# A change to a kernel

A Trainium2 kernel in raw Bass. Each change is traced through the code before it is run; then its result is given, and at the end why.

## The inputs

From the reference program:

~~~python
kernel_name = 'mk_xattn_ffn_d2_seqx_r4_4ac187'
~~~

The reference program's inputs, by name, type and shape:

~~~text
x: float32 [4, 1024, 256]
ctx_1024: float32 [4, 64, 256]
L0_xattn_conv_w: float32 [4, 256, 256]
L0_xattn_conv_b: float32 [256]
L0_ffn_routing_W: float32 [8, 256]
L0_ffn_expert_bias: float32 [8]
L0_ffn_sW1: float32 [256, 128]
L0_ffn_sb1: float32 [128]
L0_ffn_sW2: float32 [128, 256]
L0_ffn_sb2: float32 [256]
L0_ffn_rW1: float32 [8, 256, 128]
L0_ffn_rb1: float32 [8, 128]
L0_ffn_rW2: float32 [8, 128, 256]
L0_ffn_rb2: float32 [8, 256]
L1_xattn_Wq: float32 [256, 1024]
L1_xattn_bq: float32 [1024]
L1_xattn_Wk: float32 [256, 1024]
L1_xattn_bk: float32 [1024]
L1_xattn_Wv: float32 [256, 1024]
L1_xattn_bv: float32 [1024]
L1_xattn_Wo: float32 [1024, 256]
L1_xattn_bo: float32 [256]
L1_ffn_Wr: float32 [256, 8]
L1_ffn_W1: float32 [8, 256, 384]
L1_ffn_W2: float32 [8, 384, 256]
L1_ffn_W3: float32 [8, 256, 384]
~~~

## The kernel

This version passes the check below. Parts that the changes do not touch are left out, as marked.

~~~python
from contextlib import ExitStack
import numpy as np
import concourse.bass as bass
from concourse import mybir
F32 = mybir.dt.float32
F32R = mybir.dt.float32r
BF16 = mybir.dt.bfloat16
I32 = mybir.dt.int32
ALU = mybir.AluOpType
ACT = mybir.ActivationFunctionType
AX = mybir.AxisListType
P = 128
NB, T, D = 4, 1024, 256
DC = D // P
S = 64
TILES = NB * T // P
BT = T // P
BATCHES = ((0, 1, 2), (3,))
GROUPS = len(BATCHES)
G0 = [g[0] * BT for g in BATCHES]
GT = [len(g) * BT for g in BATCHES]
GM = max(GT)
E = 8
E9 = E + 1
H0, H1 = 128, 384
QT = 4
QN = QT * P
QUADS = TILES // QT
LG = 2
LT = TILES // LG
LQ = QUADS // LG
LS = 2 * LT + E
# ... lines 33 to 42 stand in the diff
CONV = 512
RATE = 4
# ... lines 45 to 51 stand in the diff
MAGIC = 1597463007.0
def build(nc, x, ctx_in, conv_w, conv_b, rout_w, rout_b, sw1, sb1, sw2, sb2, rw1, rb1, rw2, rb2,
          wq, bq, wk, bk, wv, bv, wo, bo, wr, w1, w2, w3, out):
    st = ExitStack()
    with st:
        st.enter_context(nc.allow_non_contiguous_dma(reason="bias columns and router weights, small"))
        def sb(name, shape, dt=F32, stack=st):
            return stack.enter_context(nc.sbuf_tensor(name, shape, dt))
        def sem(name):
            return st.enter_context(nc.semaphore(name))
        X = sb("X", [P, TILES, D])
        crow = sb("crow", [65, 2 * D + P])
        zero4 = sb("zero4", [P, XW])
        def carve(mem, at, n, pattern=None, **k):
            v = mem[:, at:at + n]
            return v.rearrange(pattern, **k) if pattern else v
# ... lines 68 to 72 left out
        cols = sb("cols", [P, COLS])
# ... lines 74 to 82 left out
        ta, tb, tc_ = (sb(n, [P, TILES * E]) for n in ("ta", "tb", "tc"))
        L = sb("L", [P, TILES, E])
        oh12 = sb("oh12", [P, 2, TILES, E])
        oh1, oh2 = oh12[:, 0, :, :], oh12[:, 1, :, :]
        wk12 = sb("wk12", [P, 2 * TILES * E])
# ... lines 88 to 90 left out
        hot2 = sb("hot2", [P, 2, TILES])
# ... lines 92 to 95 left out
        segm = sb("segm", [P, GROUPS, E * GM])
        segl = segm[:, 1, E * GT[1]:E * GT[1] + E * LT]
        thr = sb("thr", [P, GM])
        slotno = sb("slotno", [P, SM])
        te, ti, ones8 = (sb(n, [P, E]) for n in ("te", "ti", "ones8"))
        wt = [sb(f"wt{k}", [P, TILES]) for k in range(2)]
# ... lines 102 to 108 stand in the diff
        colb = sb("colb", [P, PAIRS])
# ... lines 110 to 115 stand in the diff
        s1 = ExitStack()
        N0 = sb("N0", [P, TILES, XW], stack=s1)
        wq_sb, wk_sb, wv_sb = (sb(n, [P, DC, NHEAD * DH], stack=s1)[:, :, :] for n in ("wq_sb", "wk_sb", "wv_sb"))
        wo_sb = sb("wo_sb", [P, PAIRS, D], stack=s1)[:, :, :]
        wqT = sb("wqT", [P, PAIRS, D], stack=s1)[:, :, :]
        kvbd = sb("kvbd", [P, 4, NB * P], stack=s1)
# ... lines 122 to 150 left out
        N = [None, sb("N1", [P, GT[1], XW])]
        B = sb("B", [P, 4096])
        s3 = ExitStack()
# ... lines 154 to 157 left out
        vraw = B[:, 0:2048].rearrange("p (m n) -> p m n", m=4)
        def pieces(v, k):
            v = v[k][:, :, :]
            return v.rearrange("p c (m n) -> p (c m) n", n=512) if v.shape[1] == DC else v.rearrange("p (m c) n -> p m (c n)", c=2)
        pr = [sb(f"pr{k}", [P, HK], stack=s3)[:, :] for k in range(2)]
        prh, prl = (sb(n, [P, HK], F32R, s3) for n in ("prh", "prl"))
        xn_a = [sb(f"xna{k}", [P, D], stack=s3)[:, :] for k in range(2)]
        xah, xal = ([sb(f"{n}{k}", [P, DC, P], F32R, s3) for k in range(2)] for n in ("xah", "xal"))
        N[0] = sb("N0g", [P, GT[0], XW], stack=s3)
        s3.close()
        w13l = sb("w13l", [P, DC, E, 2 * H1], F32R)
        w2_sb = sb("w2_sb", [P, HC1, E, D])
# ... lines 170 to 189 stand in the diff
            u_norm q_cs
            pre_t pre_ts wqt_p wqt_sb k_p k_sb v_p v_sb a_p vw_p st_sb st_out00 st_out01 st_out02 st_out10 st_out11 st_out12 st_out20 st_out21 st_out22 st_out30 st_out31 st_out32
            b2_in b2_hi b2_lo b2_zero sw_in rw_in
            l_sa l_sb l_sc2 l_nr l_tp l_xa l_xd l_lg l_lt l_tn l_ev l_su l_hs l_sy l_xu
            f_tp f_xt f_h f_hs f_y f_ys
            l_ga l_gb
            n_r t_p xt_a xt_d ro_p ro_sb ro_t
# ... lines 197 to 203 stand in the diff
                self.eng, self.own, self.n = eng, own, 0
            def meet(self):
                self.n += 1
                self.eng.drain()
                self.eng.sem_inc(s[self.own], 1)
# ... lines 209 to 213 left out
        def _(sp):
# ... lines 215 to 219 left out
            def memory_rows(b):
# ... lines 221 to 223 left out
                sp.dma_start(N0[:, t0 + 4:t0 + 7, 0:D],
                             x[b, CONV + S:T - S, :].rearrange("(t p) d -> p t d", p=P)).then_inc(s[f"s_in{b}"], 16)
# ... lines 226 to 269 left out
            def routed_rows(g):
# ... lines 271 to 278 left out
                first, last = LS * g, LS * g + LS
                def load(j):
                    if j >= XB:
                        sp.wait_ge(s["f_ys"], j - XB + 1)
                    sp.dma_start(fx[j % XB], XS[j * P:j * P + P, :]).then_inc(s[f"xs_in{j % XB}"], 16)
                for j in range(first, first + AHEAD):
                    load(j)
                for j in range(first, last):
                    if j + AHEAD < last:
                        load(j + AHEAD)
                    sp.wait_ge(s["f_ys"], j + 1)
                    sp.dma_start(YL[g][(j - first) * P:(j - first + 1) * P, :], fy[j % YB]).then_inc(s[f"ys_out{j % YB}"], 16)
# ... lines 291 to 338 stand in the diff
                        sp.wait_ge(s["av_ld"], 8)
                    else:
# ... lines 341 to 346 stand in the diff
                        if i == 2:
                            sp.wait_ge(s["a_xu"], TILES)
                        c, e = i // 2, E // 2 * (i % 2)
                        for half, w in enumerate((w1, w3)):
                            sp.dma_start(w13l[:, c, e:e + E // 2, half * H1:half * H1 + H1].bitcast(F32),
                                         w[e:e + E // 2, c * P:c * P + P, :].rearrange("e p h -> p e h")).then_inc(s[f"w_in{i}"], 16)
                    sp.wait_ge(s["sc2"], 16 * GT[0])
                    for c in range(HC1):
# ... lines 355 to 362 stand in the diff
            po.memset(ones[:, :], 1.0)
            po.memset(sh1[:, :], 0.0)
            po.drain()
            po.affine_select(out=ident[:, :], in_=ident[:, :], compare_op=ALU.not_equal, fill=1.0,
                             base=0, pattern=[[-1, P]], channel_multiplier=1)
            po.drain()
            po.sem_inc(s["consts"], 1)
# ... lines 370 to 379 left out
            po.affine_select(out=sel, in_=sel, compare_op=ALU.not_equal, fill=1.0,
                             base=P - S // RATE, pattern=[[-(S // RATE), NB], [-1, P]], channel_multiplier=1)
# ... lines 382 to 384 left out
            po.sem_inc(s["consts"], 1)
# ... lines 386 to 389 left out
            po.sem_inc(s["b2_zero"], 1)
# ... lines 391 to 397 left out
            po.memset(N0[:, :, D:XW], 0.0)
            po.memset(upper[:, :], 0.0)
            po.memset(ones_b[:, :], 1.0)
            po.memset(ones8[:, :], 1.0)
            po.memset(segm[:, :, :], 1.0)
# ... lines 403 to 408 stand in the diff
            po.drain()
            for g in range(GROUPS):
                po.memset(segm[:, g, 0:E * GT[g]].rearrange("p (e t) -> p e t", e=E)[:, :, 0:1], 0.0)
            po.memset(segl.rearrange("p (e t) -> p e t", e=E)[:, :, 0:1], 0.0)
            po.affine_select(out=upper[:, :], in_=upper[:, :], compare_op=ALU.is_ge, fill=1.0,
                             base=0, pattern=[[-1, P]], channel_multiplier=1)
            po.drain()
            po.sem_inc(s["consts"], 1)
# ... lines 417 to 424 left out
            def send_rows(g):
                po.wait_ge(s[f"zeroed{g}"], 16 * (1, PAIRS)[g])
                po.wait_ge(s["rout"], g + 1)
                half = LT // 2
# ... lines 429 to 431 left out
                for t, done in parts:
                    po.wait_ge(s[done], 16 * half * (g + 1))
# ... lines 434 to 436 left out
            def collect(b, k, t0, t1):
                if k:
                    po.wait_ge(s["l_ga"], 16 * BT * (b + 1))
                    if b:
                        po.wait_ge(s["l_gb"], 16 * BT * b)
                for t in range(t0, t1):
                    po.indirect_dma_start(
                        X[:, t, :], None, YL[b // 2], bass.IndirectOffsetOnAxis(ap=slot_y[k][:, t:t + 1], axis=0),
                        compute_op=ALU.add).then_inc(s["l_gb" if k else "l_ga"], 16)
            def routed_done(g):
                po.wait_ge(s["l_xu"], LQ * (g + 1))
                for b in range(YB):
                    po.wait_ge(s[f"ys_out{b}"], 16 * LS * (g + 1) // YB)
            for g in range(LG):
                send_rows(g)
            routed_done(0)
            for b in range(2):
# ... lines 454 to 461 stand in the diff
                raw, high, low = ((araw, Ah, Al), (vraw, Vh, Vl))[v]
                po.tensor_tensor(pieces(low, k)[:, m, :], raw[:, m, :], pieces(high, k)[:, m, :].bitcast(F32),
                                 ALU.subtract).then_inc(s["av_l"], 1)
            def scale(n):
                v = pr[n % 2].rearrange("p (h n) -> p h n", n=S)
                po.wait_ge(s["a_sm"], n + 1)
                po.tensor_tensor(v, v, sm[n % 2][:, :].rearrange("p (a b) -> p a b", b=1).to_broadcast([P, NHEAD, S]),
                                 ALU.mult).then_inc(s["a_pn"], 1)
            def scatter(g, k, t0, t1):
                for t in range(G0[g] + t0, G0[g] + t1):
                    po.indirect_dma_start(
                        XS, bass.IndirectOffsetOnAxis(ap=slot[k][:, t:t + 1], axis=0),
                        N[g][:, t - G0[g], :], None).then_inc(s[f"sc{k + 1}"], 16)
            def second(g):
# ... lines 476 to 498 stand in the diff
                for r in range(BT):
                    scale(b * BT + r)
# ... lines 501 to 504 left out
                    for _ in range(1 if 2 <= r < 6 else 3):
                        if late:
# ... lines 507 to 512 stand in the diff
            for r in range(BT):
                scale(G0[1] + r)
                if r < half:
                    scatter(0, 0, ahead + step * r, ahead + step * r + step)
# ... lines 517 to 521 left out
            for i in range(3):
                po.wait_ge(s["w_hi"], i + 1)
                low, high = (v[:, i // 2, E // 2 * (i % 2):E // 2 * (i % 2) + E // 2, :] for v in (w13l, w13h))
                po.tensor_tensor(low, low.bitcast(F32), high.bitcast(F32), ALU.subtract).then_inc(s["w_lop"], 1)
            po.wait_ge(s["sc2"], 16 * GT[0])
            po.wait_ge(s["rout"], LG + 2)
# ... lines 528 to 536 stand in the diff
            def mm(o, l, r, start, stop):
                return nc.tensor.matmul(o, l, r, start=start, stop=stop)
            pe.wait_ge(s["consts"], 1)
# ... lines 540 to 553 left out
            pe.wait_ge(s["consts"], 2)
# ... lines 555 to 683 left out
            def routed(g):
                first, last_ = LS * g, LS * g + LS
                def xpose(j):
                    pe.wait_ge(s[f"xs_in{j % XB}"], 16 * (j // XB + 1))
                    if j >= 2:
                        pe.wait_ge(s["f_xt"], j - 1)
                    for c in range(DC):
                        last = nc.tensor.transpose(bank[j % 2][:, c * P:c * P + P], fx[j % XB][:, c * P:c * P + P], ident[:, :])
                    last.then_inc(s["f_tp"], 1)
                def up(j):
                    pe.wait_ge(s["f_xt"], j + 1)
                    if j >= 2:
                        pe.wait_ge(s["f_hs"], j - 1)
                    for c in range(DC):
                        last = mm(bank[2 + j % 2][:, 0:P], fw1[j % 2][:, c * P:c * P + P], fxT[j % 2][:, c, :], c == 0, c == DC - 1)
                    last.then_inc(s["f_h"], 1)
                def down(j):
                    ex = pe.value_load(eid[0:1, j:j + 1], min_val=0, max_val=E - 1)
                    pe.wait_ge(s["f_hs"], j + 1)
                    if j >= 2:
                        pe.wait_ge(s["f_ys"], j - 1)
                    o = bank[(7, 5)[j % 2]][:, 0:D]
                    mm(o, fh[j % 2], rw2_sb[:, bass.ds(ex, 1), :].rearrange("p a n -> p (a n)"), True, False)
                    mm(o, ones_r, b2p[:, bass.ds(ex, 1), :].rearrange("p a n -> p (a n)"), False, True).then_inc(s["f_y"], 1)
# ... lines 708 to 738 left out
            def router(g):
                k0, quads, cols = G0[g] // QT, GT[g] // QT, E * GT[g]
# ... lines 741 to 775 left out
            def experts():
                def xpose(j, b, b4, early=False):
                    pe.wait_ge(s[f"xs_in{b4}"], (j - b4) * 4 + (16 + XS0))
                    if not early:
                        pe.wait_ge(s["e_xl"], j)
                    for c in range(DC):
                        last = nc.tensor.transpose(bank[0][:, c * P:c * P + P], xs[b4][:, c * P:c * P + P], ident[:, :])
                    last.then_inc(s["e_tp"], 1)
                def up(j, b, early=False):
# ... lines 785 to 795 left out
                def hpose(j, b, early=False):
                    pe.wait_ge(s["e_hg"], j + 1)
                    if not early:
                        pe.wait_ge(s["e_ht"], j - 1)
                    for c in range(HC1):
                        last = nc.tensor.transpose(bank[6 + b][:, c * P:c * P + P], hs[b][:, c * P:c * P + P], ident[:, :])
                    last.then_inc(s["e_htp"], 1)
                def down(j, b, early=False):
                    ex = pe.value_load(eid[0:1, bass.ds(j, 1)], min_val=0, max_val=E - 1)
                    pe.wait_ge(s["e_ht"], j + 1)
                    if not early:
                        pe.wait_ge(s["e_ys"], j)
                    for c in range(HC1):
                        last = mm(bank[1][:, 0:D], hT[b][:, c, :], w2_sb[:, c, bass.ds(ex, 1), :].rearrange("p a n -> p (a n)"),
                                  c == 0, c == HC1 - 1)
                    last.then_inc(s["e_y"], 1)
# ... lines 812 to 816 left out
                up(1, 1, True)
                hpose(0, 0, True)
                xpose(2, 0, 2)
                up(2, 0)
                hpose(1, 1, True)
# ... lines 822 to 842 stand in the diff
                    if not first:
                        pe.wait_ge(s["a_xl"], n)
                    for c in range(DC):
                        last = nc.tensor.transpose(bank[6][:, c * P:c * P + P], xn_a[b][:, c * P:c * P + P], ident[:, :])
                    last.then_inc(s["a_tp"], 1)
                def logits(n, b, k, early):
# ... lines 849 to 851 left out
                    for h in range(2):
                        cols = slice(512 * h, 512 * h + 512)
# ... lines 854 to 889 left out
                for b_ in BATCHES[g]:
                    k, first = b_ % 2, b_ * BT
# ... lines 892 to 934 left out
        def _(ac):
# ... lines 936 to 1017 left out
            def shared(g):
                def silu(q):
                    ac.wait_ge(s["l_su"], q + 1)
                    if q >= 2:
                        ac.wait_ge(s["l_sy"], q - 1)
                    act(hsh[q % 2], bank[2 + q % 2], ACT.Silu, bias=b1c[:, E:E9]).then_inc(s["l_hs"], 1)
# ... lines 1024 to 1038 left out
            def routed(g):
                first, last_ = LS * g, LS * g + LS
                def silu(j):
                    ac.wait_ge(s["f_h"], j + 1)
                    if j >= 2:
                        ac.wait_ge(s["f_y"], j - 1)
                    act(fh[j % 2], bank[2 + j % 2][:, 0:P], ACT.Silu, bias=fw1[j % 2][:, W1 - 1:W1]).then_inc(s["f_hs"], 1)
                def scale(j):
                    ac.wait_ge(s["f_y"], j + 1)
                    if j >= YB:
                        ac.wait_ge(s[f"ys_out{j % YB}"], 16 * (j // YB))
                    act(fy[j % YB], bank[(7, 5)[j % 2]][:, 0:D], ACT.Copy, scale=fx[j % XB][:, D:D + 1]).then_inc(s["f_ys"], 1)
# ... lines 1051 to 1123 left out
            def experts():
                def xcopy(j, b, b4, early=False, fresh=False):
                    ac.wait_ge(s["e_tp"], j + 1)
                    if not early:
                        ac.wait_ge(s["e_g"], j - 1)
                    if not fresh:
                        ac.wait_ge(s["e_ys"], j - 3)
                    act(wcol[:, b4:b4 + 1], xs[b4][:, D:D + 1], ACT.Copy)
                    act(xTh[b][:, :, :], bank[0][:, 0:D].rearrange("p (c n) -> p c n", c=DC), ACT.Copy).then_inc(s["e_xt"], 1)
                def silu(j, b, early=False):
                    ac.wait_ge(s["e_h"], j + 1)
                    if not early:
                        ac.wait_ge(s["e_htp"], j - 1)
                    act(hs[b], bank[2 + b][:, 0:H1], ACT.Silu).then_inc(s["e_hs"], 1)
# ... lines 1138 to 1145 stand in the diff
                silu(1, 1, True)
                xcopy(2, 0, 2, False, True)
                silu(2, 0)
                xcopy(3, 1, 3, False, True)
                scale(0, 0, 0, True)
# ... lines 1151 to 1170 stand in the diff
                    if not early:
                        ac.wait_ge(s["a_lg"], n - 1)
                    act(xah[b][:, :, :], bank[6][:, 0:D].rearrange("p (c n) -> p c n", c=DC), ACT.Copy).then_inc(s["a_xh"], 1)
# ... lines 1174 to 1176 left out
                def phigh(n, first):
# ... lines 1178 to 1180 left out
                    for h in range(2):
                        act(prh[:, 512 * h:512 * h + 512], bank[4 + h], ACT.Copy).then_inc(s["a_ph"], 1)
                def split_high(k, m, v):
                    raw, high = ((araw, Ah), (vraw, Vh))[v]
                    act(pieces(high, k)[:, bass.ds(m, 1), :], raw[:, bass.ds(m, 1), :], ACT.Copy).then_inc(s["av_h"], 1)
# ... lines 1186 to 1194 left out
                def step(n, r, at, first, split=None):
                    if at >= 2:
                        phigh(n + (r - 2), first)
                    if split:
                        split_high(*split, 0)
                    if at < GT[g] - 1 and not (g and at == 0):
                        xhigh(n + (r + 1), 1 - r, first and at == 0)
                    if split:
                        split_high(*split, 1)
                    expo(n + r, r)
# ... lines 1205 to 1231 left out
        def _(ve):
            meet = Marks(ve, "bar_dve").meet
            tt, ts, stt = nc.vector.tensor_tensor, nc.vector.tensor_scalar, nc.vector.scalar_tensor_tensor
            def bc(v, n):
                return v.rearrange("p (a b) -> p a b", b=1).to_broadcast([P, v.shape[1], n])
            def rep(v, n):
                return v.rearrange("p (b a) -> p b a", b=1).to_broadcast([P, n, v.shape[1]])
# ... lines 1239 to 1366 left out
            def places(n, cols, prefix, totals, tot_, inc_, cm, heads, base, nslots, at, t0, done):
                e3 = "p (e t) -> p e t"
                ta_, tb_ = ta[:, 0:cols], tb[:, 0:cols]
# ... lines 1370 to 1373 left out
                last_t = inc_.rearrange(e3, e=E)[:, :, n - 1:n]
# ... lines 1375 to 1385 left out
                tb3 = tb_.rearrange(e3, e=E)
# ... lines 1387 to 1390 left out
                wk = wk12[:, 0:2 * cols].rearrange("p (k t e) -> p k t e", k=2, e=E)
# ... lines 1392 to 1428 left out
                ve.sem_inc(s["rout"], 1)
# ... lines 1430 to 1433 left out
            def routed(g):
# ... lines 1435 to 1438 left out
                for j in range(LS * g, LS * g + LS):
# ... lines 1440 to 1451 left out
                    if g and i >= 0 and i % 4 == 0 and i < 32:
# ... lines 1453 to 1455 left out
                        tt(pieces(low, 0)[:, m, :], raw[:, m, :], pieces(high, 0)[:, m, :].bitcast(F32), ALU.subtract).then_inc(s["av_ld"], 1)
            def routed_norm(b):
                ve.wait_ge(s["l_gb"], 16 * BT * (b + 1))
# ... lines 1459 to 1469 left out
            shared_add(LQ)
            shared_add(LQ + 1)
# ... lines 1472 to 1477 stand in the diff
                ln_finish(xstats, t0, TILES, shifted=g == 0)
                if g == 0:
                    ve.wait_ge(s["consts"], 4)
                def rows_in(k):
                    for t in range(QT * k, QT * k + QT):
# ... lines 1483 to 1492 left out
                ve.wait_ge(s["ro_t"], k0 + quads)
# ... lines 1494 to 1502 left out
                tt(M3, oh1[:, 0:n, :], oh2[:, 0:n, :], ALU.add).then_inc(s["r_m"], 1)
                w0, w1_ = wt[0][:, t0:t0 + n], wt[1][:, t0:t0 + n]
                tt(w1_, m2[:, 0:n], m1[:, 0:n], ALU.subtract).then_inc(s["spa"], 1)
                ve.wait_ge(s["spd"], LG + g + 1)
                ts(w0, w1_, 1.0, None, ALU.add)
                ve.drain()
                nc.vector.reciprocal(w0, w0)
                ve.drain()
# ... lines 1511 to 1519 stand in the diff
                    tt(low, low.bitcast(F32), high.bitcast(F32), ALU.subtract).then_inc(s["w_lod"], 1)
            def experts():
                def gate(j, b):
                    ve.wait_ge(s["e_hs"], j + 1)
                    ve.wait_ge(s["e_g"], j + 1)
                    tt(hs[b], bank[4 + b][:, 0:H1], hs[b], ALU.mult).then_inc(s["e_hg"], 1)
                def hcopy(j, b, early=False):
                    ve.wait_ge(s["e_htp"], j + 1)
# ... lines 1528 to 1563 stand in the diff
                def rows_in(n, b, early):
                    if not early:
                        ve.wait_ge(s["a_tp"], n - 1)
                    ts(xn_a[b], row(X, n), meanp[:, bass.ds(n, 1)], rstd[:, bass.ds(n, 1)], ALU.subtract, ALU.mult).then_inc(s["a_xn"], 1)
                def xlow(n, b, early):
                    ve.wait_ge(s["a_xh"], n + 1)
                    if not early:
                        ve.wait_ge(s["a_lg"], n - 1)
                    tt(xal[b][:, :, :], bank[6][:, 0:D].rearrange("p (c n) -> p c n", c=DC), xah[b][:, :, :].bitcast(F32),
                       ALU.subtract).then_inc(s["a_xl"], 1)
                def shift(n, b, early):
# ... lines 1575 to 1580 left out
                    tt(pr[b].rearrange("p (h n) -> p h n", n=S), lg, bc(mx[:, :], S), ALU.subtract).then_inc(s["a_sub"], 1)
# ... lines 1582 to 1586 left out
                def plow(n, first):
                    for h in range(2):
# ... lines 1589 to 1591 left out
                        cols = slice(512 * h, 512 * h + 512)
                        last = tt(prl[:, cols], bank[4 + h], prh[:, cols].bitcast(F32), ALU.subtract)
                    last.then_inc(s["a_pl"], 1)
                def add(n):
# ... lines 1596 to 1673 left out
~~~

## The check

Each version is built for the chip and then run in the instruction-level simulator with its race detector on. The run must end, and the outputs must be finite and agree with the reference within bounds. A version can fail by a data race, a semaphore race, a deadlock, NaN or inf, wrong values, a read of memory that it has not written, or a refusal by the build. The simulator fills memory that was never written with NaN and refuses most reads of bytes that still belong to an earlier tile. The race detector takes semaphore waits and drains, with what follows from them, as order. Queue order serves between TensorE's matmuls and transposes, except in the row-tile case below; on another engine it does not order a compute instruction's write after an earlier compute instruction's read, whatever the distance. It also counts as data races, when nothing orders them, two engines on one PSUM bank and 32-partition quadrant, reads included; two matmuls from different row tiles of one tiling mode into one bank and quadrant; and two Pool instructions in which different Q7 cores both read or both write the same 16 partitions, the cores being counted from each operand's start partition. A wait on an engine's compute instruction covers its earlier compute instructions. Most reads of SBUF or PSUM bytes last written under another tensor's name are refused, padding included.

## Change 1, to the kernel above

~~~diff
--- before.py
+++ after.py
@@ -33,10 +33,13 @@
 LA = LG * LS
 HC1 = H1 // P
 XW = 260
-SLOTS = [2 * n + E for n in GT]
-SLOT0 = [sum(SLOTS[:g]) for g in range(GROUPS)]
-SM = max(SLOTS)
-SA = sum(SLOTS)
+SA = 2 * TILES + E - 1
+FULL = 2 * GT[0] - E + 1
+OPEN = 2 * GT[0] + E
+EARLY = FULL // 4 * 4
+SM = SA
+ROWS = NB * T
+MERGE = 59
 NHEAD, DH = 16, 64
 PAIRS = NHEAD // 2
 HK = NHEAD * S
@@ -45,7 +48,7 @@
 DEEP = 3
 XB, YB = 8, 4
 AHEAD = 6
-XS0, YS0 = 16 * LA // XB, 16 * LA // YB
+XS0 = 16 * LA // XB
 EPS = 1e-5
 COLS = 3 * PAIRS + E9 + DC * E
 W1 = DC * H0 + 1
@@ -102,7 +105,9 @@
         slots, slots_y = (sb(n, [P, 2, TILES], I32) for n in ("slots", "slots_y"))
         slot, slot_y = ([v[:, k, :] for k in range(2)] for v in (slots, slots_y))
         eid_f = sb("eid_f", [P, SM])
-        eid = sb("eid", [P, SA], I32)
+        eid = sb("eid", [P, LA], I32)
+        e_f, left, first_open = (sb(n, [P, E]) for n in ("e_f", "left", "first_open"))
+        opened = sb("opened", [P, 2])
         mx = sb("mx", [P, NHEAD])
         sm = [sb(f"sm{k}", [P, NHEAD]) for k in range(2)]
         xstats = sb("xstats", [P, TILES, 6])
@@ -110,6 +115,9 @@
         meanp = sb("meanp", [P, TILES])
         warm = sb("warm", [P, 8])
         minus = sb("minus", [P, 1])
+        sy = ExitStack()
+        ym = sb("ym", [P, 2, 2, QT, D], stack=sy)
+        sy.close()
         araw = sb("araw", [P, 4, HK // 2])
         small_raw = araw[0:COLS, 0, 0:P]
         Cx = araw[:, 2:4, :].rearrange("p a (b n) -> p (a b) n", n=D)
@@ -170,20 +178,21 @@
         w13h = sb("w13h", [P, DC, E, 2 * H1], F32R)
         xs = [carve(B, XW * k, XW) for k in range(4)]
         xTh, xTl = ([sb(f"{n}{k}", [P, DC, P], F32R) for k in range(2)] for n in ("xTh", "xTl"))
-        hs = [carve(B, 1552 + H1 * k, H1) for k in range(2)]
-        hT = [carve(B, 2320 + H1 * k, H1, "p (c n) -> p c n", c=HC1) for k in range(2)]
-        ys = [carve(B, 3088 + 256 * k, 256) for k in range(2)]
+        hs = [carve(B, 1040 + H1 * k, H1) for k in range(2)]
+        hT = [carve(B, 1808 + H1 * k, H1, "p (c n) -> p c n", c=HC1) for k in range(2)]
+        ys = [carve(B, 2576 + 256 * k, 256) for k in range(YB)]
         wcol = carve(B, 3600, 4)
+        yid = L[:, :, :].rearrange("p t e -> p (t e)").bitcast(I32)[:, 0:SA]
         xnT4 = [carve(B, 1024 * k, 1024, "p (c n) -> p c n", c=DC) for k in range(2)]
         tot = carve(B, 0, E * GM)
         inc = carve(B, 256, E * GM)
-        cmp = carve(B, 2048, SM * E)
+        cmp = carve(B, 2048, OPEN * E)
         lgT = [B[0:E, 2560 + 512 * k:3072 + 512 * k] for k in range(2)]
         psum = st.enter_context(nc.psum_tensor("psum", [P, 8, 512], F32))
         bank = [psum[:, k, :] for k in range(8)]
-        XS = nc.dram_tensor("xs_dram", [SA * P, XW], F32).ap()
+        XS = nc.dram_tensor("xs_dram", [LA * P, XW], F32).ap()
         YL = [nc.dram_tensor(f"yl_dram{g}", [LS * P, D], F32).ap() for g in range(LG)]
-        YS = [nc.dram_tensor(f"ys_dram{g}", [SLOTS[g] * P, D], F32).ap() for g in range(GROUPS)]
+        YK = nc.dram_tensor("yk_dram", [2 * ROWS + P, D], F32).ap()
         AD = nc.dram_tensor("a_dram", [NB, P, DC, HK], F32).ap()
         VD = nc.dram_tensor("vw_dram", [NB, P, PAIRS, D], F32).ap()
         names = """consts ctx_in u_in x_in0 x_in1 x_in2 x_in3 s_in0 s_in1 s_in2 s_in3 wq_in kvo_in w_in0 w_in1 w_in2 w_in3 w_hi w_lop w_lod cols_in rest_in cw_in l1_in zeroed0 zeroed1
@@ -197,7 +206,7 @@
             spa spd r_m r_pt rout sc1 sc2
             xs_in0 xs_in1 xs_in2 xs_in3 xs_in4 xs_in5 xs_in6 xs_in7 e_tp e_xt e_xl e_h e_g e_hs e_hg e_htp e_ht e_y e_ys ys_out0 ys_out1 ys_out2 ys_out3
             a_in v_in av_ld av_h av_l a_xn a_tp a_xh a_xl a_lg a_sub a_ex a_sm a_pn a_ptp a_ph a_pl a_o a_xu
-            gat10 gat11 gat20 gat21 stored bar_pe bar_act bar_dve bar_sp""".split()
+            xs_fill y_in0 y_in1 y_out0 y_out1 y_out2 y_out3 m_add stored bar_pe bar_act bar_dve bar_sp""".split()
         s = {n: sem(n) for n in names}
         class Marks:
             def __init__(self, eng, own):
@@ -291,48 +300,59 @@
             for g in range(LG):
                 routed_rows(g)
             meet()
-            def store_rows(g):
-                half = GT[g] // 2
-                for part in range(2):
-                    sp.wait_ge(s[f"gat2{part}"], 8 * (G0[g] + GT[g]))
-                    t0, t1 = G0[g] + half * part, G0[g] + half * part + half
-                    for b in BATCHES[g]:
-                        a, z = max(t0, b * BT), min(t1, b * BT + BT)
-                        if a < z:
-                            o = out[b, (a - b * BT) * P:(z - b * BT) * P, :].rearrange("(t p) d -> p t d", p=P)
-                            sp.dma_start(o, X[:, a:z, :]).then_inc(s["stored"], 16)
             def experts():
-                def load(j, b, g, early=False):
+                def load(j, b, early=False):
                     if not early:
-                        sp.wait_ge(s["e_xt"], j - 3)
+                        sp.wait_ge(s["e_xl"], j - 3)
                     sp.dma_start(xs[b], XS[bass.ds(j * P, P), :]).then_inc(s[f"xs_in{b}"], 16)
-                def store(j, b, g):
-                    sp.wait_ge(s["e_ys"], j + 1)
-                    sp.dma_start(YS[g][bass.ds((j + (-SLOT0[g])) * P, P), :], ys[b]).then_inc(s[f"ys_out{b}"], 16)
-                def steps(h0, h1, g):
-                    with sp.Fori(h0, h1) as h_:
-                        i = h_ * 4
+                def loads(j0, j1):
+                    with sp.Fori(j0 // 4, j1 // 4) as h_:
                         for r in range(4):
-                            load(i + (r + 6), (r + 2) % 4, g)
-                            store(i + r, r % 2, g)
-                def step(j):
-                    if j + 6 < SA:
-                        load(j + 6, (j + 6) % 4, int(j + 6 >= SLOTS[0]))
-                    store(j, j % 2, int(j >= SLOTS[0]))
+                            load(h_ * 4 + r, r)
+                def landed(n):
+                    for r in range(YB):
+                        sp.wait_ge(s[f"y_out{r}"], 16 * len(range(r, n, YB)))
+                def both(c):
+                    if c >= 2:
+                        sp.wait_ge(s["m_add"], c - 1)
+                    for k in range(2):
+                        r0 = ROWS * k + QN * c
+                        sp.dma_start(ym[:, c % 2, k, :, :], YK[r0:r0 + QN, :].rearrange("(t p) d -> p t d", p=P)).then_inc(s[f"y_in{c % 2}"], 16)
+                def store(c):
+                    sp.wait_ge(s["m_add"], c + 1)
+                    b, t0 = c * QT // BT, c * QT
+                    sp.dma_start(out[b, (t0 - b * BT) * P:(t0 - b * BT + QT) * P, :].rearrange("(t p) d -> p t d", p=P),
+                                 X[:, t0:t0 + QT, :]).then_inc(s["stored"], 16)
                 sp.wait_ge(s["sc1"], 16 * GT[0])
                 sp.wait_ge(s["sc2"], 16 * GT[0])
-                for j in range(6):
-                    load(j, j % 4, 0, j < 4)
-                first, last = (SLOTS[0] - 6) // 4, (SA - 6) // 4
-                steps(0, first, 0)
+                for j in range(4):
+                    load(j, j, True)
+                loads(4, EARLY)
                 sp.wait_ge(s["sc1"], 16 * TILES)
                 sp.wait_ge(s["sc2"], 16 * TILES)
-                for j in range(4 * first, SLOTS[0]):
-                    step(j)
-                steps(SLOTS[0] // 4, last, 1)
-                store_rows(0)
-                for j in range(4 * last, SA):
-                    step(j)
+                loads(EARLY, OPEN)
+                quads = GT[0] // QT
+                for j in range(OPEN, MERGE + 3):
+                    load(j, j % 4)
+                landed(OPEN)
+                both(0)
+                both(1)
+                for j in range(MERGE + 3, MERGE + 7):
+                    load(j, j % 4)
+                for c in range(2, quads):
+                    both(c)
+                    store(c - 2)
+                    j = MERGE + 5 + c
+                    load(j, j % 4)
+                for j in range(MERGE + 5 + quads, SA):
+                    load(j, j % 4)
+                store(quads - 2)
+                store(quads - 1)
+                landed(SA)
+                for c in range(quads, QUADS):
+                    both(c)
+                for c in range(quads, QUADS):
+                    store(c)
             for g in range(GROUPS):
                 for b in range(1, NB) if g == 0 else ():
                     if b == 1:
@@ -341,6 +361,11 @@
                         sp.wait_ge(s["av_l"], 8 * (b - 1))
                     sp.dma_start(araw[:, :, :], AD[b].rearrange("p c (m n) -> p (c m) n", n=512)).then_inc(s["a_in"], 16)
                     sp.dma_start(vraw, VD[b].rearrange("p (m c) n -> p m (c n)", c=2)).then_inc(s["v_in"], 16)
+                    if b == 1:
+                        sp.wait_ge(s["consts"], 4)
+                    a, z = SA * (b - 1) // 3, SA * b // 3
+                    sp.dma_start(XS[P * a:P * z, :].rearrange("(s p) w -> p s w", p=P),
+                                 zero4[:, :].rearrange("p (a d) -> p a d", a=1).to_broadcast([P, z - a, XW])).then_inc(s["xs_fill"], 16)
                 if g == GROUPS - 1:
                     sp.wait_ge(s["a_o"], TILES - BT)
                     for i in range(4):
@@ -355,8 +380,7 @@
                         sp.dma_start(w2_sb[:, c, :, :], w2[:, c * P:c * P + P, :].rearrange("e p n -> p e n")).then_inc(s["l1_in"], 16)
             meet()
             experts()
-            store_rows(1)
-            sp.wait_ge(s["stored"], 16 * (NB + 2))
+            sp.wait_ge(s["stored"], 16 * QUADS)
         @block.gpsimd
         def _(po):
             po.memset(ident[:, :], 0.0)
@@ -403,6 +427,8 @@
             po.iota(prio[:, :], pattern=[[-1, E]], base=E, channel_multiplier=0,
                     allow_small_or_imprecise_dtypes=True)
             po.iota(thr[:, :], pattern=[[P, GM]], base=0, channel_multiplier=0,
+                    allow_small_or_imprecise_dtypes=True)
+            po.iota(e_f[:, :], pattern=[[1, E]], base=0, channel_multiplier=0,
                     allow_small_or_imprecise_dtypes=True)
             po.iota(slotno[:, :], pattern=[[1, SM]], base=0, channel_multiplier=0,
                     allow_small_or_imprecise_dtypes=True)
@@ -454,8 +480,16 @@
                 for k in range(2):
                     collect(b, k, b * BT, b * BT + BT)
             after(1)
+            def numbers(g, k):
+                po.iota(N[g][:, :, D + 1], pattern=[[P, GT[g]]], base=ROWS * k + P * G0[g], channel_multiplier=1,
+                        allow_small_or_imprecise_dtypes=True)
             for g in range(GROUPS):
                 po.memset(N[g][:, :, D:XW], 0.0)
+            po.iota(zero4[:, D + 1:D + 2], pattern=[[0, 1]], base=2 * ROWS, channel_multiplier=1,
+                    allow_small_or_imprecise_dtypes=True)
+            po.drain()
+            for g in range(GROUPS):
+                numbers(g, 0)
             po.drain()
             po.sem_inc(s["consts"], 1)
             def split_low(k, m, v):
@@ -476,23 +510,13 @@
                 t0, n = G0[g], GT[g]
                 po.wait_ge(s["sc1"], 16 * (t0 + n))
                 po.tensor_copy(N[g][:, :, D:D + 1], wt[1][:, t0:t0 + n].rearrange("p (t a) -> p t a", a=1))
+                numbers(g, 1)
                 po.drain()
-            def gather(g):
-                for b in range(2):
-                    po.wait_ge(s[f"ys_out{b}"], 8 * (SLOT0[g] + SLOTS[g]) + YS0)
-                half = GT[g] // 2
-                for k in range(2):
-                    for part in range(2):
-                        t0 = G0[g] + half * part
-                        if k:
-                            po.wait_ge(s[f"gat1{part}"], 8 * (G0[g] + GT[g]))
-                        for t in range(t0, t0 + half):
-                            po.indirect_dma_start(
-                                X[:, t, :], None, YS[g],
-                                bass.IndirectOffsetOnAxis(ap=slot_y[k][:, t:t + 1], axis=0),
-                                compute_op=ALU.add).then_inc(s[f"gat{k + 1}{part}"], 16)
-                for part in range(2):
-                    po.wait_ge(s[f"gat2{part}"], 8 * (G0[g] + GT[g]))
+            def spread(j):
+                po.wait_ge(s["e_ys"], j + 1)
+                po.indirect_dma_start(
+                    YK, bass.IndirectOffsetOnAxis(ap=yid[:, j:j + 1], axis=0),
+                    ys[j % YB], None).then_inc(s[f"y_out{j % YB}"], 16)
             routed_done(1)
             late = [(b, k, t) for b in (2, 3) for k in range(2) for t in range(b * BT, b * BT + BT)]
             for b in BATCHES[0]:
@@ -507,6 +531,7 @@
                             b_, k_, t_ = late.pop(0)
                             collect(b_, k_, t_, t_ + 1)
             po.wait_ge(s["rout"], LG + 1)
+            po.wait_ge(s["xs_fill"], 16 * 3)
             half, step = BT // 2, 5
             ahead = GT[0] - half * step
             scatter(0, 0, 0, ahead)
@@ -528,9 +553,8 @@
             scatter(1, 0, 0, GT[1])
             second(1)
             scatter(1, 1, 0, GT[1])
-            po.wait_ge(s["sc2"], 16 * TILES)
-            gather(0)
-            gather(1)
+            for j in range(SA):
+                spread(j)
         @block.tensor
         def _(pe):
             meet = Marks(pe, "bar_pe").meet
@@ -822,21 +846,25 @@
                 xpose(3, 1, 3)
                 pe.wait_ge(s["l1_in"], 16 * HC1)
                 down(0, 0, True)
-                with pe.Fori(0, (SA - 4) // 4) as h_:
-                    i = h_ * 4
+                def step(t, r):
+                    j, b = t + (r + 3), (r + 3) % 2
+                    up(j, b)
+                    hpose(t + (r + 2), 1 - b)
+                    xpose(t + (r + 4), 1 - b, r)
+                    down(t + (r + 1), b)
+                loops = (SA - 4) // 4
+                with pe.Fori(0, loops) as h_:
                     for r in range(4):
-                        j, b = i + (r + 3), (r + 3) % 2
-                        up(j, b)
-                        hpose(i + (r + 2), 1 - b)
-                        xpose(i + (r + 4), 1 - b, r)
-                        down(i + (r + 1), b)
+                        step(h_ * 4, r)
+                for r in range(SA - 4 - 4 * loops):
+                    step(4 * loops, r)
                 z = SA - 1
-                up(z, 1)
-                hpose(z - 1, 0)
-                down(z - 2, 1)
-                hpose(z, 1)
-                down(z - 1, 0)
-                down(z, 1)
+                up(z, z % 2)
+                hpose(z - 1, 1 - z % 2)
+                down(z - 2, z % 2)
+                hpose(z, z % 2)
+                down(z - 1, 1 - z % 2)
+                down(z, z % 2)
             def attention(g, begin=True, rest=True):
                 def xpose(n, b, first):
                     pe.wait_ge(s["a_xn"], n + 1)
@@ -1138,8 +1166,8 @@
                 def scale(j, b, b4, early=False):
                     ac.wait_ge(s["e_y"], j + 1)
                     if not early:
-                        ac.wait_ge(s[f"ys_out{b}"], (j - b) * 8 + YS0)
-                    act(ys[b], bank[1][:, 0:D], ACT.Copy, scale=wcol[:, b4:b4 + 1]).then_inc(s["e_ys"], 1)
+                        ac.wait_ge(s[f"y_out{b4}"], (j - b4) * 4)
+                    act(ys[b4], bank[1][:, 0:D], ACT.Copy, scale=wcol[:, b4:b4 + 1]).then_inc(s["e_ys"], 1)
                 xcopy(0, 0, 0, True, True)
                 silu(0, 0, True)
                 xcopy(1, 1, 1, True, True)
@@ -1151,20 +1179,23 @@
                 silu(3, 1)
                 xcopy(4, 0, 0)
                 scale(1, 1, 1, True)
+                def step(i, r, early=False):
+                    silu(i + (r + 4), r % 2)
+                    xcopy(i + (r + 5), 1 - r % 2, (r + 1) % 4)
+                    scale(i + (r + 2), r % 2, (r + 2) % 4, early and r < 2)
                 loops = (SA - 5) // 4
-                with ac.Fori(0, loops) as h_:
-                    i = h_ * 4
+                for r in range(4):
+                    step(0, r, True)
+                with ac.Fori(1, loops) as h_:
                     for r in range(4):
-                        silu(i + (r + 4), r % 2)
-                        xcopy(i + (r + 5), 1 - r % 2, (r + 1) % 4)
-                        scale(i + (r + 2), r % 2, (r + 2) % 4)
+                        step(h_ * 4, r)
                 for j in range(4 * loops + 4, SA):
                     silu(j, j % 2)
                     if j + 1 < SA:
                         xcopy(j + 1, 1 - j % 2, (j + 1) % 4)
                     scale(j - 2, j % 2, (j - 2) % 4)
-                scale(SA - 2, 0, 2)
-                scale(SA - 1, 1, 3)
+                for j in (SA - 2, SA - 1):
+                    scale(j, j % 2, j % 4)
             def attention(g, begin=True, rest=True):
                 def xhigh(n, b, early):
                     ac.wait_ge(s["a_tp"], n + 1)
@@ -1472,6 +1503,99 @@
             routed(1)
             routed_norm(0)
             meet()
+            def positions(cols, n, t0):
+                wk = wk12[:, 0:2 * cols].rearrange("p (k t e) -> p k t e", k=2, e=E)
+                tt(wk, oh12[:, :, 0:n, :], tb[:, 0:cols].rearrange("p (a e t) -> p a t e", a=1, e=E).to_broadcast([P, 2, n, E]), ALU.mult)
+                ve.drain()
+                nc.vector.tensor_reduce(hot2[:, :, 0:n], wk, AX.X, ALU.add)
+                ve.drain()
+                nc.vector.tensor_copy(slots[:, :, t0:t0 + n], hot2[:, :, 0:n])
+                ve.drain()
+                ve.sem_inc(s["rout"], 1)
+            def places_full():
+                n, cols, e3 = GT[0], E * GT[0], "p (e t) -> p e t"
+                prefix, totals, tot_, inc_ = bank[4][:, 0:cols], bank[5][:, 0:cols], tot[:, 0:cols], inc[:, 0:cols]
+                ta_, tb_, cm = ta[:, 0:cols], tb[:, 0:cols], cmp[:, 0:OPEN * E].rearrange("p (j e) -> p j e", e=E)
+                ta3, tb3 = ta_.rearrange(e3, e=E), tb_.rearrange(e3, e=E)
+                past, delta, start, behind, back = (tc_[:, 0:E], tc_[:, E:2 * E], tc_[:, 2 * E:3 * E], tc_[:, 64:64 + OPEN], tc_[:, 128:128 + OPEN])
+                nc.vector.tensor_copy(tot_, totals)
+                ve.drain()
+                nc.vector.tensor_tensor_scan(inc_, segm[:, 0, 0:cols], tot_, 0.0, ALU.mult, ALU.add)
+                ve.drain()
+                last_t = inc_.rearrange(e3, e=E)[:, :, n - 1:n]
+                stt(ta3, last_t.to_broadcast([P, E, n]), float(1 - P), rep(thr[:, 0:n], E), ALU.add, ALU.is_gt)
+                tt(tb_, inc_, tot_, ALU.subtract)
+                ve.drain()
+                nc.vector.tensor_reduce(te[:, :], ta3, AX.X, ALU.add)
+                tt(tb_, prefix, tb_, ALU.add)
+                ve.drain()
+                nc.vector.tensor_tensor_scan(ti[:, :], ones8[:, :], te[:, :], 0.0, ALU.mult, ALU.add)
+                stt(left[:, :], te[:, :], float(-P), last_t.rearrange("p e a -> p (e a)"), ALU.mult, ALU.add)
+                ts(past, te[:, :], float(P), None, ALU.mult)
+                ve.drain()
+                full = ti[:, E - 1:E]
+                stt(delta, e_f[:, :], full, ti[:, :], ALU.add, ALU.subtract)
+                tt(start, ti[:, :], te[:, :], ALU.subtract)
+                tt(cm, bc(slotno[:, 0:OPEN], E), rep(ti[:, :], OPEN), ALU.is_ge)
+                ts(behind, slotno[:, 0:OPEN], full, None, ALU.subtract)
+                ts(first_open[:, :], e_f[:, :], full, float(P), ALU.add, ALU.mult)
+                ts(opened[:, 0:1], full, float(E), None, ALU.add)
+                tt(ta3, tb3, bc(past, n), ALU.is_ge)
+                ve.drain()
+                nc.vector.tensor_reduce(eid_f[:, 0:OPEN], cm, AX.X, ALU.add)
+                ts(back, behind, 0.0, float(-E), ALU.is_ge, ALU.mult)
+                stt(ta3, bc(delta, n), float(P), ta3, ALU.mult, ALU.mult)
+                stt(tb3, bc(start, n), float(P), tb3, ALU.mult, ALU.add)
+                ve.drain()
+                ts(behind, behind, 0.0, float(E - 1), ALU.max, ALU.min)
+                tt(eid_f[:, 0:OPEN], eid_f[:, 0:OPEN], back, ALU.add)
+                tt(tb_, tb_, ta_, ALU.add)
+                ve.drain()
+                tt(eid[:, 0:OPEN], eid_f[:, 0:OPEN], behind, ALU.add)
+                positions(cols, n, G0[0])
+            def rest_ahead():
+                behind, part = tc_[:, 64:64 + SA - FULL - E], tc_[:, 128:128 + SA - FULL - E]
+                ts(behind, slotno[:, FULL + E:SA], opened[:, 0:1], None, ALU.subtract)
+                ve.drain()
+                ts(part, behind, 0.0, float(E), ALU.is_lt, ALU.mult)
+                ve.drain()
+                stt(part, behind, 0.0, part, ALU.min, ALU.add)
+                ve.drain()
+            def places_rest():
+                n, cols, e3, m = GT[1], E * GT[1], "p (e t) -> p e t", SA - FULL - E
+                prefix, totals, tot_, inc_ = bank[4][:, 0:cols], bank[5][:, 0:cols], tot[:, 0:cols], inc[:, 0:cols]
+                ta_, tb_, cm = ta[:, 0:cols], tb[:, 0:cols], cmp[:, 0:m * E].rearrange("p (j e) -> p j e", e=E)
+                ta3, tb3 = ta_.rearrange(e3, e=E), tb_.rearrange(e3, e=E)
+                count, jump, behind, part = tc_[:, 0:E], tc_[:, E:2 * E], tc_[:, 64:64 + m], tc_[:, 128:128 + m]
+                nc.vector.tensor_copy(tot_, totals)
+                ve.drain()
+                nc.vector.tensor_tensor_scan(inc_, segm[:, 1, 0:cols], tot_, 0.0, ALU.mult, ALU.add)
+                ve.drain()
+                tt(count, left[:, :], inc_.rearrange(e3, e=E)[:, :, n - 1], ALU.add)
+                tt(tb_, inc_, tot_, ALU.subtract)
+                ve.drain()
+                tt(ta3, bc(count, n), rep(thr[:, 1:n + 1], E), ALU.is_gt)
+                tt(tb_, prefix, tb_, ALU.add)
+                ve.drain()
+                nc.vector.tensor_reduce(te[:, :], ta3, AX.X, ALU.add)
+                tt(tb3, tb3, bc(left[:, :], n), ALU.add)
+                ve.drain()
+                nc.vector.tensor_tensor_scan(ti[:, :], ones8[:, :], te[:, :], 0.0, ALU.mult, ALU.add)
+                ts(ta_, tb_, float(P), None, ALU.is_ge)
+                ve.drain()
+                tt(jump, ti[:, :], te[:, :], ALU.subtract)
+                tt(cm, bc(behind, E), rep(ti[:, :], m), ALU.is_ge)
+                tt(tb3, tb3, bc(first_open[:, :], n), ALU.add)
+                ve.drain()
+                stt(jump, jump, float(E - 1), e_f[:, :], ALU.add, ALU.subtract)
+                nc.vector.tensor_reduce(eid_f[:, 0:m], cm, AX.X, ALU.add)
+                ve.drain()
+                stt(ta3, bc(jump, n), float(P), ta3, ALU.mult, ALU.mult)
+                stt(eid[:, FULL + E:SA], eid_f[:, 0:m], float(E - 1), part, ALU.min, ALU.add)
+                ve.drain()
+                tt(tb_, tb_, ta_, ALU.add)
+                ve.drain()
+                positions(cols, n, G0[1])
             def router(g):
                 t0, n, k0 = G0[g], GT[g], G0[g] // QT
                 quads, cols = n // QT, E * n
@@ -1511,9 +1635,10 @@
                 tt(w1_, w1_, w0, ALU.mult)
                 ve.drain()
                 nc.vector.tensor_copy(N[g][:, :, D:D + 1], w0.rearrange("p (t a) -> p t a", a=1))
+                if g == GROUPS - 1:
+                    rest_ahead()
                 ve.wait_ge(s["r_pt"], LG + g + 1)
-                places(n, cols, bank[4][:, 0:cols], bank[5][:, 0:cols], tot[:, 0:cols], inc[:, 0:cols],
-                       cmp[:, 0:SLOTS[g] * E].rearrange("p (j e) -> p j e", e=E), segm[:, g, 0:cols], SLOT0[g] * P, SLOTS[g], SLOT0[g], t0, "rout")
+                (places_full if g == 0 else places_rest)()
                 if g == GROUPS - 1:
                     ve.wait_ge(s["w_hi"], 4)
                     low, high = (v[:, 1, E // 2:E, :] for v in (w13l, w13h))
@@ -1528,36 +1653,47 @@
                     if not early:
                         ve.wait_ge(s["e_y"], j - 1)
                     nc.vector.tensor_copy(hT[b].rearrange("p c n -> p (c n)"), bank[6 + b][:, 0:H1]).then_inc(s["e_ht"], 1)
-                def xlow(j, b, early=False):
+                def xlow(j, b, b4, early=False):
                     ve.wait_ge(s["e_xt"], j + 1)
                     if not early:
                         ve.wait_ge(s["e_g"], j - 1)
+                    nc.vector.tensor_copy(yid[:, bass.ds(j, 1)], xs[b4][:, D + 1:D + 2])
                     tt(xTl[b][:, :, :], bank[0][:, 0:D].rearrange("p (c n) -> p c n", c=DC), xTh[b][:, :, :].bitcast(F32),
                        ALU.subtract).then_inc(s["e_xl"], 1)
-                xlow(0, 0, True)
-                xlow(1, 1, True)
+                def merge(c):
+                    ve.wait_ge(s[f"y_in{c % 2}"], 16 * 2 * (c // 2 + 1))
+                    v = X[:, QT * c:QT * c + QT, :]
+                    tt(v, v, ym[:, c % 2, 0, :, :], ALU.add)
+                    ve.drain()
+                    tt(v, v, ym[:, c % 2, 1, :, :], ALU.add).then_inc(s["m_add"], 1)
+                def step(i, r, last=False):
+                    gate(i + r, r % 2)
+                    hcopy(i + (r - 1), 1 - r % 2)
+                    if not last:
+                        xlow(i + (r + 1), 1 - r % 2, (r + 1) % 4)
+                xlow(0, 0, 0, True)
+                xlow(1, 1, 1, True)
                 gate(0, 0)
                 gate(1, 1)
                 hcopy(0, 0, True)
-                xlow(2, 0)
+                xlow(2, 0, 2)
                 gate(2, 0)
                 hcopy(1, 1, True)
-                xlow(3, 1)
+                xlow(3, 1, 3)
                 gate(3, 1)
                 hcopy(2, 0)
-                xlow(4, 0)
-                with ve.Fori(2, SA // 2 - 1) as h_:
-                    i = h_ * 2
-                    for b in range(2):
-                        gate(i + b, b)
-                        hcopy(i + (b - 1), 1 - b)
-                        xlow(i + (b + 1), 1 - b)
-                gate(SA - 2, 0)
-                hcopy(SA - 3, 1)
-                xlow(SA - 1, 1)
-                gate(SA - 1, 1)
-                hcopy(SA - 2, 0)
-                hcopy(SA - 1, 1)
+                xlow(4, 0, 0)
+                with ve.Fori(1, MERGE // 4 + 1) as h_:
+                    for r in range(4):
+                        step(h_ * 4, r)
+                quads = GT[0] // QT
+                for j in range((MERGE // 4 + 1) * 4, SA):
+                    step(j // 4 * 4, j % 4, j == SA - 1)
+                    if 0 <= j - MERGE - 4 < quads:
+                        merge(j - MERGE - 4)
+                hcopy(SA - 1, (SA - 1) % 2)
+                for c in range(quads, QUADS):
+                    merge(c)
             def attention(g, begin=True, rest=True):
                 def row(v, n):
                     return v[:, bass.ds(n, 1), :].rearrange("p a n -> p (a n)")
~~~

### Trace

1. Hunks in order.
- Constants: SA=71, FULL=41, OPEN=56, EARLY=40, MERGE=59. `slotno` and `eid_f` grow to 71.
- New `e_f`, `left`, `first_open`, `opened`; `ym` (16 KiB) on a stack closed at once.
- `B` recarved, `ys` now four buffers; `yid` is a view of `L`; YS replaced by `YK` [8320, 256].
- Semaphores `xs_fill`, `y_in*`, `y_out*`, `m_add` replace `gat*`.
- SP: new load, merge-read and store order; refill of XS from `zero4`.
- Pool: row numbers in column D+1, `spread` instead of `gather`.
- PE, ACT: loops for odd SA. DVE: `places_full`, `places_rest`, `yid` copy, `merge`.

2. Is SA enough? Group 0 has 48·128 assignments, so its full slots number 41 to 48. Then come 8 open slots, then extras. With remainder R·128 the open and extra slots are at most R+7, and full+R=64, giving 71. Group 0 ends at slot full+7 ≤ 55, so OPEN=56 covers it. Slots 0..39 hold only full group 0 slots, so EARLY is safe against group 1's scatter.

3. `places_full`. `te` counts count−127 > 128t, i.e. floor(count/128). A rank below `past` lands at start·128+rank. Otherwise delta·128 is added, giving (full+e)·128+rank−te·128. For `eid`, j<full counts `ti` ≤ j; for j ≥ full the count 8 is cancelled by `back`, and `behind` clamped to 0..7 is added. Each in-place rewrite (`behind`, `eid_f`, `tb_`, `ta3`) has a `ve.drain()` after the earlier readers. `tc_` uses 0..23, 64..119 and 128..183 of 256 columns. Correct.

4. `places_rest`. m=22, columns 49..70. count ≤ 127+1024=1151, and `thr[:, 1:9]` reaches 1024, so `te` reaches 8 as required. A rank ≥128 goes to slot full+7+start+rank//128, the first extra being full+8. `eid` for behind<0 is behind+8 = slot−full; unused slots clamp to 7. `rest_ahead` writes `tc_` from column 64 before the `r_pt` wait. Whether M3, read by PE then, lies there is in omitted lines. No finding can rest on that.

5. Space in `B`: xs to 1040, hs 1040..1807, hT 1808..2575, ys 2576..3599, wcol 3600. No overlap. `cmp` ends at 2048+448=2496, below lgT at 2560. `ym` covers `araw` and the next 8 KiB, laid out first for `N0`; who owns them after `s1` rests on left-out lines. Its first writes come after the meet and `landed(OPEN)`, and its own DMA writes precede `merge`'s reads.

6. The XS refill. Thirds are 0..23, 23..47, 47..71. SP waits `consts` 4, which follows the iota of `zero4[:, D+1]` and a drain. Can Pool's wait for 48 deadlock? The b=3 fill waits `av_l` 16, fed by splits of batches 1 and 2 that belong to the attention loop before that wait. It closes. All three increments are needed, so the shared count is not ambiguous. `second(g)` waits `sc1` before `numbers(g, 1)`, so first-scatter reads are finished.

7. Loads: 0..3, 4..39, 40..55, 56..61, 62..65, 66..69, 70: each once. `load(j)` waits `e_xl` ≥ j−3, so xlow(j−4) has read column D+1; it followed `e_xt`, hence also PE's transposes and ACT's wcol read. Slot 4 has `xs_in0` = 16+16+160, matching PE's wait.

8. PE: 16 loop trips reach up(66), three singles reach up(69), and the tail does 70 with z%2=0. ACT: i=0..60 reaches silu(67), then 68..70; scale(4) waits `y_out0` ≥16, scale(0..3) are early. DVE: loop trips do 4..59, singles 60..70, with hcopy(70) last. Buffers agree in parity.

9. Merge handshake. `both(0)` waits `landed(56)` = 14·16 per semaphore, with loads through 61 already issued, so slot 55 can finish. merge(0) follows xlow(64), whose load precedes both(2)'s wait. Then load(66) follows store(0), xlow(66) precedes merge(2), and so on to load(69). No cycle. merge(c) waits 32·(c//2+1), and both(c) waits merge(c−2), so counts cannot mix. `stored` reaches 16·8.

10. Does `spread` read ordered data? `yid` is written before the `e_xl` increment, the matmul depends on it, and `e_ys` comes later. The buffer `ys[j%4]` is reused only after `y_out`. Real rows have unique numbers row+4096k, and merges read only rows below 8192. All of these close.

11. Are writes to YK ordered against each other? Padding rows keep the `zero4` number, 8192+p. Within one slot these are distinct. Across slots they repeat: a padded position 127 in any slot names row 8319. There are 71·128−8192 = 896 padding rows over 128 dump rows, so every dump row is written seven times on average. Each expert's last slot is padded at its upper partitions, and entirely unused slots are at the tail.
What orders spread(j) and spread(j+1)? Each waits only `po.wait_ge(s["e_ys"], j + 1)`. ACT waits `y_out` for slot j−4 alone, so ordering exists at distance 4 or more, through another semaphore. At distances 1 to 3 there is none. The Trainium skill (DMA: Bandwidth & Descriptors) states that two DMAs through the same engine are not ordered, only a completion semaphore orders them. Eight experts' partial slots plus unused ones make near pairs practically certain: 896 dump writes must fit in 71 slots, clustered at 41..70.
The values do not matter: weight 0 gives zeros and nobody reads those rows. The accesses are nonetheless unordered write-write in DRAM.

12. Does the earlier scatter pattern show that such pairs are tolerated? Scatters into XS name distinct rows, and loads concurrent with group 1's scatter touch other slots. That fits a detector with real addresses, or one that leaves out indirect destinations. It does not settle the question.

13. Weighing: numbering, counts, buffers and handshakes close. The one fault found is the dump rows 8192..8319, written by neighbouring spreads with no wait between them. It would not alter the result, so it shows only if the detector resolves indirect destinations. The forecast is a data race, with passing nearly as likely.

Verdict before the run: it fails with a data race (chance of passing: 44 in 100).

### Result

The version failed with a data race.

~~~text
RaceCondition: Single-core race (core 0)
WRITE(yk_dram) without proper synchronization with prior op WRITE(yk_dram) that updates y_out1 to 224, but this WRITE only waited on y_out1 >= 208. Both are SDMA packets (numbered per (queue, engine) ring, over the whole run, in the order their producers registered them): prior is packet #249 on SWDGE queue 0 (qPoolDynamic) engine 4; current is packet #251 on SWDGE queue 0 (qPoolDynamic) engine 4: same ring (engine 4), but no packet from #249 up to (not including) #251 carries DMB or WB, and a bit on the later packet itself orders nothing before it. Remedy: DMB or WB on the earlier packet (or  [cut]
Prior Instruction I-1779 :  PL DMACopy out=[dt.float32@yk_dram_set:[[256, 8320], [1, 256]]] in=[dt.float32@B_set+2832:[[4096, 128], [1, 256]], dt.int32@L_set+53:[[256, 128], [1, 1]], R[Pool_last_index_1777]] queue=qPoolDynamic mode=Copy oob_is_err=True cce_op=AluOpType.bypass single_packet=False ant_dge_precooked=False  update:S[y_out1]+=16
Current Instruction I-1787 :  PL DMACopy out=[dt.float32@yk_dram_set:[[256, 8320], [1, 256]]] in=[dt.float32@B_set+3344:[[4096, 128], [1, 256]], dt.int32@L_set+55:[[256, 128], [1, 1]], R[Pool_last_index_1785]] queue=qPoolDynamic mode=Copy oob_is_err=True cce_op=AluOpType.bypass single_packet=False ant_dge_precooked=False  update:S[y_out3]+=16
~~~

## Trying a fix

Step 11 found it. `y_out1` 224 and 208 are slots 53 and 49, and `y_out3` marks slot 55: 53 and 55 share dump rows at distance two. Neighbouring slots need separate dump rows; four sets suffice, since `scale` orders distance four.

~~~diff
--- before.py
+++ after.py
@@ -193,5 +193,5 @@
         XS = nc.dram_tensor("xs_dram", [LA * P, XW], F32).ap()
         YL = [nc.dram_tensor(f"yl_dram{g}", [LS * P, D], F32).ap() for g in range(LG)]
-        YK = nc.dram_tensor("yk_dram", [2 * ROWS + P, D], F32).ap()
+        YK = nc.dram_tensor("yk_dram", [2 * ROWS + YB * P, D], F32).ap()
         AD = nc.dram_tensor("a_dram", [NB, P, DC, HK], F32).ap()
         VD = nc.dram_tensor("vw_dram", [NB, P, PAIRS, D], F32).ap()
@@ -486,4 +486,5 @@
             for g in range(GROUPS):
                 po.memset(N[g][:, :, D:XW], 0.0)
+            po.memset(zero4[:, D + 2:D + 3], 1.0)
             po.iota(zero4[:, D + 1:D + 2], pattern=[[0, 1]], base=2 * ROWS, channel_multiplier=1,
                     allow_small_or_imprecise_dtypes=True)
@@ -1658,5 +1659,5 @@
                     if not early:
                         ve.wait_ge(s["e_g"], j - 1)
-                    nc.vector.tensor_copy(yid[:, bass.ds(j, 1)], xs[b4][:, D + 1:D + 2])
+                    stt(yid[:, bass.ds(j, 1)], xs[b4][:, D + 2:D + 3], float(P * b4), xs[b4][:, D + 1:D + 2], ALU.mult, ALU.add)
                     tt(xTl[b][:, :, :], bank[0][:, 0:D].rearrange("p (c n) -> p c n", c=DC), xTh[b][:, :, :].bitcast(F32),
                        ALU.subtract).then_inc(s["e_xl"], 1)
~~~

Padding carries 1 in column D+2 and real rows 0, so only padding moves by 128·(j%4), within 8704 rows. Slots at distances 1 to 3 become disjoint, and `y_out` orders equal residues. The new memset has the iota's place before the same drain. Column D+2 seems unused elsewhere. The main risk is a later fault, in the merge or at its reads of `YK`, that this race hid. Chance of passing: 75 in 100.

The patched version passed the check.

The pass confirms that dump blocks by j%4 close the reported race, and it shows no later fault; the patched version was not run on a chip. It is a cure with no wait added: neighbouring spreads stay unordered but touch different rows. It gives up 384 more rows of `YK`. That column D+2 is otherwise unused rests partly on left-out lines.

## Why change 1 failed

The deciding rule comes from the message and the Trainium skill (DMA: Bandwidth & Descriptors): a ring does not order one packet's write after an earlier packet's write, so scatters that share a row need a completion wait between them. Before the change SP's `store` gave each slot its own rows of `YS`, and there were no dump rows.

On a chip the outputs would be unharmed: `both` reads rows below 8192 only, so the order of dump writes cannot reach a result (not run).

The trace in hindsight. The forecast was right, and step 11 decided it. Step 12's doubt, whether the detector resolves indirect destinations, is settled: the printed output pattern covers all of `yk_dram`, yet the patched version still has unordered spreads at distances 1 to 3 and is clean once their rows differ. Step 4's question about M3 and step 5's about the bytes beyond `araw` rested on left-out lines; the patched version keeps both arrangements and passed in the simulator. Step 6's handshake also leaned partly on left-out split calls.

To carry over. When padding rows of several indirect scatters are sent to dump rows, check that scatters sharing a dump row are ordered by a completion wait, or rotate the dump rows over as many blocks as there are scatters in flight, even if nobody reads them.
